# Attention phase: the forward run-maximum scan takes its input from PSUM, and the PSUM banks of the transposes are reassigned

A Trainium2 kernel in raw Bass, reviewed for correctness before it was run.

## The reference

~~~python
import numpy as np
import jax
import jax.numpy as jnp
def _softmax(x, axis=-1):
    return jax.nn.softmax(x, axis=axis)
def _gelu(x):
    return jax.nn.gelu(x, approximate=True)
def _silu(x):
    return jax.nn.silu(x)
def _sigmoid(x):
    return jax.nn.sigmoid(x)
def _layernorm(x, axis=-1, eps=1e-05):
    m = jnp.mean(x, axis=axis, keepdims=True)
    v = jnp.var(x, axis=axis, keepdims=True)
    return (x - m) / jnp.sqrt(v + eps)
def _scatter_add(tgt, idx, src, axis=0):
    return tgt.at[idx].add(src)
def _segment_sum(src, seg, n):
    return jax.ops.segment_sum(src, seg, n)
kernel_name = 'mk_gnn_preln_d2_gnn_r64_03459a'
def setup_inputs(seed: int=0):
    np.random.seed(seed)
    _w = jnp.asarray
    def _rec_inputs():
        import jax
        import jax.numpy as jnp
        _gk = jax.random.key(seed)
        x = -0.0005121 + 1.001 * jax.random.normal(jax.random.fold_in(_gk, 1), (50000, 64), jnp.float32)
        src = jax.random.randint(jax.random.fold_in(_gk, 2), (25000,), 0, 50000, jnp.int32)
        dst = jax.random.randint(jax.random.fold_in(_gk, 3), (25000,), 0, 50000, jnp.int32)
        _o = jnp.argsort(dst, stable=True)
        src = src[_o]
        dst = dst[_o]
        edge_attr_2 = jax.random.uniform(jax.random.fold_in(_gk, 12), (25000, 2), jnp.float32, 0.0, 1)
        edge_attr_3 = 0.00117183 + 1.0004 * jax.random.normal(jax.random.fold_in(_gk, 13), (25000, 3), jnp.float32)
        return (x, src, dst, edge_attr_2, edge_attr_3)
    x, src, dst, edge_attr_2, edge_attr_3 = _rec_inputs()
    def _L0_gnn_setup():
        import jax, jax.numpy as jnp
        import numpy as np
        K = 5
        def spline_conv(x, edge_index, pseudo, W, root, bias):
            N = x.shape[0]
            src, dst = (edge_index[0], edge_index[1])
            xk = jnp.einsum('ni,kio->nko', x, W)
            v = pseudo * (K - 1)
            bot = jnp.floor(v)
            frac = v - bot
            bot = bot.astype(jnp.int32)
            msg = jnp.zeros((src.shape[0], W.shape[2]), dtype=x.dtype)
            for s0 in (0, 1):
                for s1 in (0, 1):
                    b0 = frac[:, 0] if s0 else 1.0 - frac[:, 0]
                    b1 = frac[:, 1] if s1 else 1.0 - frac[:, 1]
                    basis = b0 * b1
                    idx = jnp.clip(bot[:, 0] + s0, 0, K - 1) + K * jnp.clip(bot[:, 1] + s1, 0, K - 1)
                    msg = msg + basis[:, None] * xk[src, idx]
            agg = jax.ops.segment_max(msg, dst, num_segments=N)
            agg = jnp.where(jnp.isfinite(agg), agg, jnp.zeros_like(agg))
            return agg + x @ root + bias
        key = jax.random.key(seed)
        ks = jax.random.split(key, 8)
        N, E, C = (50000, 25000, 64)
        Cin = C
        s = 1.0 / np.sqrt(25 * Cin)
        return {'x': jax.random.normal(ks[0], (N, C), dtype=jnp.float32), 'edge_index': jax.random.randint(ks[1], (2, E), 0, N, dtype=jnp.int32), 'edge_attr': jax.random.uniform(ks[2], (E, 2), dtype=jnp.float32), 'W1': jax.random.normal(ks[3], (25, C, C), dtype=jnp.float32) * s, 'root1': jax.random.normal(ks[4], (C, C), dtype=jnp.float32) / np.sqrt(C), 'bias1': jnp.zeros((C,), dtype=jnp.float32), 'W2': jax.random.normal(ks[5], (25, C, C), dtype=jnp.float32) * s, 'root2': jax.random.normal(ks[6], (C, C), dtype=jnp.float32) / np.sqrt(C), 'bias2': jnp.zeros((C,), dtype=jnp.float32)}
    _L0_gnn_all = _L0_gnn_setup()
    _L0_gnn_in = {k: v for k, v in _L0_gnn_all.items() if k in ('W1', 'root1', 'bias1', 'W2', 'root2', 'bias2')}
    del _L0_gnn_all
    def _L1_gnn_setup():
        import jax, jax.numpy as jnp
        import numpy as np
        M = 50000
        E = 12500
        C_IN = 64
        C_OUT = 64
        DIM = 3
        RADIUS = 1.0
        EPS = 1e-05
        def layer_norm(x, g, b):
            mu = jnp.mean(x, axis=-1, keepdims=True)
            var = jnp.mean((x - mu) ** 2, axis=-1, keepdims=True)
            return (x - mu) * jax.lax.rsqrt(var + EPS) * g + b
        key = jax.random.key(seed)
        ks = jax.random.split(key, 12)
        inv = 1.0 / np.sqrt(C_OUT)
        return {'source': jax.random.randint(ks[0], (E,), 0, M), 'target': jax.random.randint(ks[1], (E,), 0, M), 'features': jax.random.normal(ks[2], (M, C_IN), dtype=jnp.float32), 'hood_coords': jax.random.normal(ks[3], (E, DIM), dtype=jnp.float32), 'Wd1': jax.random.normal(ks[4], (DIM, C_OUT), dtype=jnp.float32) / np.sqrt(DIM), 'bd1': jnp.zeros((C_OUT,), jnp.float32), 'g1': jnp.ones((C_OUT,), jnp.float32), 'b1': jnp.zeros((C_OUT,), jnp.float32), 'Wd2': jax.random.normal(ks[5], (C_OUT, C_OUT), dtype=jnp.float32) * inv, 'bd2': jnp.zeros((C_OUT,), jnp.float32), 'g2': jnp.ones((C_OUT,), jnp.float32), 'b2': jnp.zeros((C_OUT,), jnp.float32), 'W1': jax.random.normal(ks[6], (C_IN, C_OUT), dtype=jnp.float32) / np.sqrt(C_IN), 'W2': jax.random.normal(ks[7], (C_IN, C_OUT), dtype=jnp.float32) / np.sqrt(C_IN), 'W3': jax.random.normal(ks[8], (C_IN, C_OUT), dtype=jnp.float32) / np.sqrt(C_IN)}
    _L1_gnn_all = _L1_gnn_setup()
    _L1_gnn_in = {k: v for k, v in _L1_gnn_all.items() if k in ('Wd1', 'bd1', 'g1', 'b1', 'Wd2', 'bd2', 'g2', 'b2', 'W1', 'W2', 'W3')}
    del _L1_gnn_all
    return {'x': x, 'src': src, 'dst': dst, 'edge_attr_2': edge_attr_2, 'edge_attr_3': edge_attr_3, 'L0_gnn_W1': _L0_gnn_in['W1'], 'L0_gnn_root1': _L0_gnn_in['root1'], 'L0_gnn_bias1': _L0_gnn_in['bias1'], 'L0_gnn_W2': _L0_gnn_in['W2'], 'L0_gnn_root2': _L0_gnn_in['root2'], 'L0_gnn_bias2': _L0_gnn_in['bias2'], 'L1_gnn_Wd1': _L1_gnn_in['Wd1'], 'L1_gnn_bd1': _L1_gnn_in['bd1'], 'L1_gnn_g1': _L1_gnn_in['g1'], 'L1_gnn_b1': _L1_gnn_in['b1'], 'L1_gnn_Wd2': _L1_gnn_in['Wd2'], 'L1_gnn_bd2': _L1_gnn_in['bd2'], 'L1_gnn_g2': _L1_gnn_in['g2'], 'L1_gnn_b2': _L1_gnn_in['b2'], 'L1_gnn_W1': _L1_gnn_in['W1'], 'L1_gnn_W2': _L1_gnn_in['W2'], 'L1_gnn_W3': _L1_gnn_in['W3']}
def reference(x, src, dst, edge_attr_2, edge_attr_3, L0_gnn_W1, L0_gnn_root1, L0_gnn_bias1, L0_gnn_W2, L0_gnn_root2, L0_gnn_bias2, L1_gnn_Wd1, L1_gnn_bd1, L1_gnn_g1, L1_gnn_b1, L1_gnn_Wd2, L1_gnn_bd2, L1_gnn_g2, L1_gnn_b2, L1_gnn_W1, L1_gnn_W2, L1_gnn_W3):
    import jax
    import jax.numpy as jnp
    def _L0_gnn_ref(x, edge_index, edge_attr, W1, root1, bias1, W2, root2, bias2):
        import jax, jax.numpy as jnp
        import numpy as np
        K = 5
        def spline_conv(x, edge_index, pseudo, W, root, bias):
            N = x.shape[0]
            src, dst = (edge_index[0], edge_index[1])
            xk = jnp.einsum('ni,kio->nko', x, W)
            v = pseudo * (K - 1)
            bot = jnp.floor(v)
            frac = v - bot
            bot = bot.astype(jnp.int32)
            msg = jnp.zeros((src.shape[0], W.shape[2]), dtype=x.dtype)
            for s0 in (0, 1):
                for s1 in (0, 1):
                    b0 = frac[:, 0] if s0 else 1.0 - frac[:, 0]
                    b1 = frac[:, 1] if s1 else 1.0 - frac[:, 1]
                    basis = b0 * b1
                    idx = jnp.clip(bot[:, 0] + s0, 0, K - 1) + K * jnp.clip(bot[:, 1] + s1, 0, K - 1)
                    msg = msg + basis[:, None] * xk[src, idx]
            agg = jax.ops.segment_max(msg, dst, num_segments=N)
            agg = jnp.where(jnp.isfinite(agg), agg, jnp.zeros_like(agg))
            return agg + x @ root + bias
        h = jax.nn.relu(spline_conv(x, edge_index, edge_attr, W1, root1, bias1))
        out = spline_conv(h, edge_index, edge_attr, W2, root2, bias2)
        return out
    def _L1_gnn_ref(source, target, features, hood_coords, Wd1, bd1, g1, b1, Wd2, bd2, g2, b2, W1, W2, W3):
        import jax, jax.numpy as jnp
        import numpy as np
        M = 50000
        E = 12500
        C_IN = 64
        C_OUT = 64
        DIM = 3
        RADIUS = 1.0
        EPS = 1e-05
        def layer_norm(x, g, b):
            mu = jnp.mean(x, axis=-1, keepdims=True)
            var = jnp.mean((x - mu) ** 2, axis=-1, keepdims=True)
            return (x - mu) * jax.lax.rsqrt(var + EPS) * g + b
        m = features.shape[0]
        x = hood_coords / RADIUS
        d = jax.nn.gelu(layer_norm(x @ Wd1 + bd1, g1, b1), approximate=False)
        d = jax.nn.gelu(layer_norm(d @ Wd2 + bd2, g2, b2), approximate=False)
        w1 = features @ W1
        w2 = features @ W2
        w3 = features @ W3
        logits = w1[target] - w2[source] + d
        seg_max = jax.ops.segment_max(logits, target, num_segments=m)
        seg_max = jnp.where(jnp.isfinite(seg_max), seg_max, 0.0)
        e = jnp.exp(logits - seg_max[target])
        denom = jax.ops.segment_sum(e, target, num_segments=m)
        a = e / denom[target]
        out = jax.ops.segment_sum(a * (w3[source] + d), target, num_segments=m)
        return out
    edge_index = jnp.stack([src, dst])
    h = jnp.maximum(_layernorm(x, axis=-1), 0.0)
    x = x + _L0_gnn_ref(h, edge_index, edge_attr_2, L0_gnn_W1, L0_gnn_root1, L0_gnn_bias1, L0_gnn_W2, L0_gnn_root2, L0_gnn_bias2)
    h = jnp.maximum(_layernorm(x, axis=-1), 0.0)
    x = x + _L1_gnn_ref(src, dst, h, edge_attr_3, L1_gnn_Wd1, L1_gnn_bd1, L1_gnn_g1, L1_gnn_b1, L1_gnn_Wd2, L1_gnn_bd2, L1_gnn_g2, L1_gnn_b2, L1_gnn_W1, L1_gnn_W2, L1_gnn_W3)
    return x
_drawn_inputs = setup_inputs
def setup_inputs(seed=0):
    import zlib
    import numpy as np
    out = dict(_drawn_inputs(seed))
    spreads = {'L0_gnn_bias1': (0.0, 0.1),
     'L0_gnn_bias2': (0.0, 0.1),
     'L1_gnn_bd1': (0.0, 0.1),
     'L1_gnn_g1': (1.0, 0.2),
     'L1_gnn_b1': (0.0, 0.1),
     'L1_gnn_bd2': (0.0, 0.1),
     'L1_gnn_g2': (1.0, 0.2),
     'L1_gnn_b2': (0.0, 0.1)}
    factors = {}
    for name, (base, spread) in spreads.items():
        noise = np.random.default_rng([zlib.crc32(name.encode()), seed]).standard_normal(out[name].shape)
        drawn = base * np.exp(spread * noise) if base else spread * noise
        out[name] = jnp.asarray(drawn.astype(out[name].dtype))
    for name, factor in factors.items():
        out[name] = (out[name] * factor).astype(out[name].dtype)
    return out
~~~

## The kernel before

This version passed the check below.

Parts that the change does not touch are left out, as marked.

~~~python
from contextlib import ExitStack
import concourse.bass as bass
from concourse import mybir
F32 = mybir.dt.float32
BF16 = mybir.dt.bfloat16
I32 = mybir.dt.int32
ALU = mybir.AluOpType
ACT = mybir.ActivationFunctionType
AX = mybir.AxisListType.X
P = 128
C = 64
K = 5
TPG = 4
EG = TPG * P
NPP = 8
NG = P * NPP
KC = 3
KO = K * C
KR = 2 * K - 1
ARENA = 15200
U = 68
ROW = 3 * U
SLOTS = 4
RESTART = -(2.0 ** 127)
SKIP = 1000000.0
EPS = 1e-5
UNROLL = 4
# ... lines 28 to 67 left out
def build(nc, a, out):
    E = a["src"].shape[0]
    N = a["x"].shape[0]
    EGROUPS = -(-E // EG)
    NGROUPS = -(-N // NG)
    assert EGROUPS == NGROUPS and EGROUPS % 2 == 1
    G = EGROUPS
    TILES = G * TPG
    MT = 2 * TPG
    MG = -(-TILES // MT)
    LAYER2 = ((0, MG - 6), (MG - 6, MG))
    TAILP = (N - (NGROUPS - 1) * NG) // NPP
# ... lines 80 to 82 left out
    REST = E % P
    with ExitStack() as ctx:
        def sb(name, shape, dt=F32):
            return ctx.enter_context(nc.sbuf_tensor(name, shape, dt))
        def sem(name):
            return ctx.enter_context(nc.semaphore(name))
        def pair(name):
            return [sem(name + "_even"), sem(name + "_odd")]
        def steps(name, names):
            return Steps(sem(name), names)
        def signals(prefix, names):
            return {n: steps(f"{prefix}_{n}", n) for n in names.split()}
        T1 = nc.dram_tensor("T1", (3 * N, U), F32, kind="Internal").ap()
        M2 = nc.dram_tensor("M2", (TILES * P + 1, C), F32, kind="Internal").ap()
        MT2 = nc.dram_tensor("MT2", (C, TILES * P), F32, kind="Internal").ap()
        B2 = nc.dram_tensor("B2", (TILES * P, 2 * C), F32, kind="Internal").ap()
        begins_d = nc.dram_tensor("begins_d", (TILES * P + 2,), BF16, kind="Internal").ap()
        ends_d = nc.dram_tensor("ends_d", (TILES * P,), BF16, kind="Internal").ap()
# ... lines 101 to 127 left out
        DT = sb("DT", [P, MG * MT // 2, P])
# ... lines 129 to 179 left out
        V = conv_mem.take([P, TPG, K * C])
        ZT = [conv_mem.take([P, K, P]) for _ in (0, 1)]
        Z = [conv_mem.take([P, TPG // 2, K * P]) for _ in (0, 1)]
        agg = [conv_mem.take([C, EG]) for _ in (0, 1)]
        ehT = conv_mem.take([P, 4 * P])
        be = [conv_mem.take([P, TPG, 2 * C]) for _ in (0, 1)]
# ... lines 186 to 191 left out
        b2 = [att_mem.take([P, TPG, 2 * C]) for _ in (0, 1)]
        runs = [att_mem.take([C, EG]) for _ in (0, 1)]
        XR, rstd = (att_mem.take([P, EG]) for _ in (0, 1))
        pp = att_mem.take([P, EG])
        full = [att_mem.take([C, EG]) for _ in (0, 1)]
        held = [att_mem.take([P, EG + 1]) for _ in (0, 1)]
        sums = [att_mem.take([P, EG]) for _ in (0, 1)]
        rec = [att_mem.take([P, TPG, C])]
        XT = [att_mem.take([P, EG]) for _ in (0, 1)]
# ... lines 201 to 212 left out
        PREP = 10
        COLS = len(turns)
        ROW_LOADS = 16 * 19
        MLP_WEIGHTS = 16 * (2 + 1 + 2 * len(mcol))
        WEIGHTS = 16 * (2 * (K + 4) + 6)
        bank = [ctx.enter_context(nc.psum_tensor(f"bank{i}", [P, 512], F32)) for i in range(8)]
# ... lines 219 to 251 left out
        def half_of(g):
            return slice(g.parity * TPG, g.parity * TPG + TPG)
        m1 = signals("mlp1", "copy turn turned product square keep var")
        m2 = signals("mlp2", "norm turn gelu product keep square var")
        m3 = signals("mlp3", "norm turn gelu")
        s_mvar, s_mroot = sem("mlp_variances"), sem("mlp_roots")
        def end_of(eng, steps_, n=G):
            eng.wait_ge(steps_.sem, n * len(steps_.names))
        def conv_sems(n):
            s = {
                "nload": pair(f"c{n}_nload"), "nstore": pair(f"c{n}_nstore"), "cut": pair(f"c{n}_cut"),
                "z": steps(f"c{n}_z", "z0 z1 z2 z3"), "turn": steps(f"c{n}_turn", "t0 t1 t2 t3"), "prod": steps(f"c{n}_prod", "m0 m1 m2 m3"),
                "zt": steps(f"c{n}_zt", "zt0 zt1 zt2 zt3"), "comb": steps(f"c{n}_comb", "v0 v1 v2 v3 pair quad msg"),
                "npe": steps(f"c{n}_npe", "nt nr"), "out": steps(f"c{n}_out", "out" if n == 1 else "acc out"),
                **signals(f"c{n}", "mt agg at row xn nts"),
            }
            if n == 1:
                s.update(signals("c1", "gidx sidx rowid esum ecen esq evar nsum ncen nsq nvar root a0r"))
                s["gathered"], s["scattered"] = pair("c1_gathered"), [sem(f"c1_scattered_{i}") for i in range(SLOTS)]
                s["xstore"] = pair("c1_xstore")
                s["norm"] = steps("c1_norm", "mean eps rstd")
            else:
                s.update(signals("c2", "h idx et ets er"))
                s["gathered"] = [sem(f"c2_gathered_{i}") for i in range(SLOTS)]
                s["gidx"] = steps("c2_gidx", "src dst")
                s["base"] = steps("c2_base", "acc out")
                s["mstore"], s["tstore"], s["bstore"] = pair("c2_mstore"), pair("c2_tstore"), pair("c2_bstore")
            return s
        cs = {1: conv_sems(1), 2: conv_sems(2)}
        at = {
            "gathered": [sem(f"a_gathered_{i}") for i in range(SLOTS)], "scattered": [sem(f"a_scattered_{i}") for i in range(SLOTS)],
            "x1": steps("a_x1", "src dst"), "rstd": steps("a_rstd", "ln exp"),
            "bload": pair("a_bload"), "rload": pair("a_rload"), "cut": [sem(f"a_cut_{i}") for i in range(SLOTS)],
            "q": steps("a_q", "q1 q2"),
            "s1": steps("a_s1", "carry max rise"), "exp": steps("a_exp", "fall p gain d0"),
            "s2": steps("a_s2", "pv scan"), "rec": steps("a_rec", "ln exp"), "fin": steps("a_fin", "y out"),
            **signals("a", "gidx sidx xt xr ce sq var xts rt full ft"),
        }
        def scatter_done(eng, s):
            for slot in range(SLOTS):
                eng.wait_ge(s["scattered"][slot], 16 * TPG * ((G + SLOTS - 1 - slot) // SLOTS))
        def stores_done(eng, sems, per=16):
            for par in (0, 1):
                eng.wait_ge(sems[par], per * ((G + 1 - par) // 2))
        @block.sync
        def _(sp):
            sp.wait_ge(s_mem, 3)
            for q, name in ((0, "src"), (1, "dst")):
                v = a[name]
                sp.dma_start(rows_i[:, q, 0:P], v[0:P * P].rearrange("(t p) -> t p", p=P)).then_inc(s_rows, 16)
                sp.dma_start(rows_i[0:FULL1, q, P:2 * P],
                             v[P * P:P * P + FULL1 * P].rearrange("(t p) -> t p", p=P)).then_inc(s_rows, 16)
                sp.dma_start(rows_i[FULL1:FULL1 + 1, q, P:P + REST],
                             v[E - REST:E].rearrange("(t p) -> t p", t=1)).then_inc(s_rows, 16)
            dst = a["dst"]
            sp.dma_start(rows_i[0:1, 2, 1:P], dst[0:P - 1].rearrange("(t p) -> t p", t=1)).then_inc(s_rows, 16)
            sp.dma_start(rows_i[1:P, 2, 0:P], dst[P - 1:P * P - 1].rearrange("(t p) -> t p", p=P)).then_inc(s_rows, 16)
            sp.dma_start(rows_i[0:FULL1, 2, P:2 * P],
                         dst[P * P - 1:P * P - 1 + FULL1 * P].rearrange("(t p) -> t p", p=P)).then_inc(s_rows, 16)
            sp.dma_start(rows_i[FULL1:FULL1 + 1, 2, P:P + REST],
                         dst[E - REST - 1:E - 1].rearrange("(t p) -> t p", t=1)).then_inc(s_rows, 16)
# ... lines 313 to 328 left out
            def load_ends(s, n):
                wait(sp, s["agg"], n - 2)
                sp.sem_inc(sp_gate, 1)
                sp.dma_start(ends_cut[n.parity][:, :],
                             ends_d[bass.ds(n.from_end(G, EG), EG)].rearrange("(a e) -> a e", a=1).broadcast_to([C, EG]))\
                    .then_inc(s["cut"][n.parity], 16)
            sp.wait_ge(s_rst, 80)
# ... lines 336 to 364 left out
            def step2(g):
                if (g - 2).within(G):
                    n = g - 2
                    wait(sp, t["row"], n)
                    sp.sem_inc(sp_gate, 1)
                    sp.dma_start(M2[bass.ds(n.from_end(G, EG, 1), EG)].rearrange("(t p) c -> p t c", p=P),
                                 srow[n.slot(SLOTS)][:, :, 0:C]).then_inc(t["mstore"][n.parity], 16)
                if (g - 1).within(G):
# ... lines 373 to 379 left out
                    wait(sp, t["xn"], n - 2)
                    sp.sem_inc(sp_gate, 1)
                    wait(sp, t["out"], n - 2, "acc")
                    sp.sem_inc(sp_gate, 1)
                    rows, p = node_rows(T1n, n)
                    sp.dma_start(nt[n.parity][0:p], rows).then_inc(t["nload"][n.parity], 16)
                if (g - 1).within(G):
                    n = g - 1
                    wait(sp, t["agg"], n)
                    sp.sem_inc(sp_gate, 1)
                    sp.dma_start(MT2[:, bass.ds(n.from_end(G, EG), EG)], agg[n.parity]).then_inc(t["tstore"][n.parity], 16)
                if (g + 1).within(G):
                    load_ends(t, g + 1)
                if g.within(G):
                    wait(sp, t["base"], g, "out")
                    sp.sem_inc(sp_gate, 1)
                    sp.dma_start(B2[bass.ds(g.from_end(G, EG), EG)].rearrange("(t p) c -> p t c", p=P),
                                 be[g.parity]).then_inc(t["bstore"][g.parity], 16)
            each(sp, step2, 1, 2)
            for name in ("mstore", "tstore", "bstore"):
                stores_done(sp, t[name])
            def step3(g):
                if (g + 2).within(G):
                    n = g + 2
                    wait(sp, at["full"], n - 2)
                    sp.sem_inc(sp_gate, 1)
                    sp.dma_start(runs[n.parity][:, :], MT2[:, bass.ds(n.times(EG), EG)]).then_inc(at["rload"][n.parity], 16)
                    wait(sp, at["s1"], n - SLOTS, "max")
                    sp.sem_inc(sp_gate, 1)
                    sp.dma_start(begins_cut[n.slot(SLOTS)][:, :],
                                 begins_d[bass.ds(n.times(EG), EG + 2)].rearrange("(a e) -> a e", a=1).broadcast_to([P, EG + 2]))\
                        .then_inc(at["cut"][n.slot(SLOTS)], 16)
                if (g + 1).within(G):
                    n = g + 1
                    wait(sp, at["x1"], n - 2, "dst")
                    sp.sem_inc(sp_gate, 1)
                    sp.dma_start(b2[n.parity], B2[bass.ds(n.times(EG), EG)].rearrange("(t p) c -> p t c", p=P))\
                        .then_inc(at["bload"][n.parity], 16)
            each(sp, step3, 2, 0, ahead=2)
        @block.gpsimd
        def _(pool):
            pool.memset(ident[:, :], 0.0).then_inc(s_id, 1)
            pool.wait_ge(s_id, 1)
            pool.affine_select(out=ident[:, :], in_=ident[:, :], compare_op=ALU.not_equal, fill=1.0, base=0,
                               pattern=[[-1, P]], channel_multiplier=1).then_inc(s_id, 1)
            pool.iota(rowI[:, :], pattern=[[P, TILES]], base=1, channel_multiplier=1).then_inc(s_iota, 1)
            pool.wait_ge(s_mem, 7)
            pool.wait_ge(s_rows, ROW_LOADS)
            for i in (0, 1):
                W = a[f"L0_gnn_W{i + 1}"]
# ... lines 430 to 446 left out
            def gather(slot, table, k, width, done):
                for j in range(TPG):
                    pool.indirect_dma_start(
                        out=gath[slot][:, j, k, 0:width], out_offset=None, in_=table,
                        in_offset=bass.IndirectOffsetOnAxis(gidx[slot][:, k * TPG + j:k * TPG + j + 1], 0),
                    ).then_inc(done[slot], 16)
            def scatter(g, s, table, bound, width):
                for j in range(TPG):
                    pool.indirect_dma_start(
                        out=table,
                        out_offset=bass.IndirectOffsetOnAxis(sidx[g.slot(SLOTS)][:, j:j + 1], 0),
                        in_=srow[g.slot(SLOTS)][:, j, 0:width], in_offset=None, bounds_check=bound, oob_is_err=False,
                    ).then_inc(s["scattered"][g.slot(SLOTS)], 16)
            s = cs[1]
            def step(g):
                if (g + 3).within(G):
                    n = g + 3
                    wait(pool, s["gidx"], n)
                    wait(pool, s["ecen"], n - 2)
                    pool.sem_inc(pool_gate, 1)
                    gather(n.parity, a["x"], 0, C, s["gathered"])
                if (g - 1).within(G):
                    n = g - 1
                    if n.h is None and n.off == 0:
                        pool.wait_ge(s_zero, 16)
                    wait(pool, s["sidx"], n)
                    wait(pool, s["rowid"], n)
                    wait(pool, s["row"], n)
# ... lines 475 to 481 left out
            def step(g):
                n = g + 3
                if n.within(G):
                    wait(pool, t["gidx"], n, "dst")
                    wait(pool, t["base"], n - SLOTS, "acc")
                    wait(pool, t["idx"], n - SLOTS)
# ... lines 488 to 494 left out
            def step(g):
                if (g + 3).within(G):
                    n = g + 3
                    wait(pool, at["gidx"], n)
                    wait(pool, at["x1"], n - SLOTS, "src")
                    pool.sem_inc(pool_gate, 1)
                    gather(n.slot(SLOTS), M2, 0, C, at["gathered"])
                if (g - 1).within(G):
                    n = g - 1
                    wait(pool, at["sidx"], n)
                    wait(pool, at["fin"], n, "out")
                    pool.sem_inc(pool_gate, 1)
# ... lines 507 to 510 left out
        def _(act):
# ... lines 512 to 531 left out
            def gidx1(g):
                wait_fill(act, cs[1]["gathered"], g - 2, 16 * TPG)
                act.activation(gidx[g.parity][:, 0:TPG], back_tiles_of(srcI, g), ACT.Copy).then_inc(cs[1]["gidx"].sem, 1)
            def gidx2(g):
                wait_fill(act, cs[2]["gathered"], g - SLOTS, 32 * TPG)
                for k, t in ((0, srcI), (1, dstI)):
                    act.activation(gidx[g.slot(SLOTS)][:, k * TPG:(k + 1) * TPG], back_tiles_of(t, g), ACT.Copy)\
                        .then_inc(cs[2]["gidx"].sem, 1)
            def hat_weights():
                for k in range(K):
# ... lines 542 to 548 left out
                act.wait_ge(s_hat, 2 * K + 2)
                act.activation(A0[:, :, K:KR], A0[:, :, 0:K - 1], ACT.Copy).then_inc(s_hat, 1)
            ZP = 80
            T1z = T1.rearrange("(p r three) u -> three p r u", p=ZP, three=3)
# ... lines 553 to 557 left out
            def step(g):
                if (g + 2).within(MG):
                    e = g + 2
                    wait(act, m1["turn"], e - 2)
                    act.activation(e3s[e.parity][:, :].rearrange("p (t c) -> p t c", c=4),
                                   E3x[:, bass.ds(e.times(MT), MT), :], ACT.Copy).then_inc(m1["copy"].sem, 1)
                if (g + 1).within(MG):
                    e = g + 1
                    wait(act, m1["turn"], e)
                    wait(act, m1["product"], e - 2)
                    act.activation(e3T[e.parity], bank[e.parity][0:4 * MT, 0:P], ACT.Copy)\
                        .then_inc(m1["turned"].sem, 1)
                if g.h is None and g.off == 0:
                    hat_weights()
                if (g - 1).within(MG):
                    e = g - 1
                    wait(act, m1["keep"], e)
                    wait(act, m1["var"], e - 2)
                    act.activation(mq[e.parity][:, :, :], mc[:, bass.ds(e.times(MT), MT), :], ACT.Square)\
                        .then_inc(m1["square"].sem, 1)
# ... lines 578 to 580 left out
            def layer2(first, last):
                def step(g):
# ... lines 583 to 588 left out
                    if g.within(last, first):
                        wait(act, m2["keep"], g)
                        wait(act, m2["var"], g - 2)
                        act.activation(mq[g.parity][:, :, :], mc[:, bass.ds(g.times(MT), MT), :], ACT.Square)\
                            .then_inc(m2["square"].sem, 1)
                each(act, step, 1, 0, last, first=first)
            layer2(*LAYER2[0])
            def conv(n):
                s = cs[n]
                def step(g):
# ... lines 599 to 607 left out
                    if n == 1 and (g - 1).within(G):
                        e = g - 1
                        wait_fill(act, s["scattered"], e - SLOTS, 16 * TPG)
                        act.activation(sidx[e.slot(SLOTS)][:, :], back_tiles_of(thirdI, e), ACT.Copy)\
                            .then_inc(s["sidx"].sem, 1)
                        act.activation(srow[e.slot(SLOTS)][:, :, C], back_tiles_of(rowI, e), ACT.Copy)\
                            .then_inc(s["rowid"].sem, 1)
                    if n == 2 and g.within(G):
# ... lines 616 to 620 left out
                    if n == 2 and g.within(G):
                        wait_fill(act, s["gathered"], g, 32 * TPG)
                        act.activation(back_tiles_of(idxI, g), gath[g.slot(SLOTS)][:, :, 0, C], ACT.Copy)\
                            .then_inc(s["idx"].sem, 1)
                    if n == 1 and (g + 2).within(G):
# ... lines 626 to 647 left out
                    if (g - 1).within(G):
# ... lines 649 to 652 left out
                        act.activation(srow[e.slot(SLOTS)][:, :, 0:C],
                                       bank[5][:, 0:TPG * C].rearrange("p (t c) -> p t c", c=C), ACT.Copy)\
                            .then_inc(s["row"].sem, 1)
                each(act, step, 3, 1, ahead=3)
# ... lines 657 to 661 left out
                wait_fill(act, cs[1]["gathered"], Group(None, G - 2 + g), 16 * TPG)
            scatter_done(act, cs[1])
            for g in range(SLOTS):
                gidx2(Group(None, g))
            layer2(*LAYER2[1])
            conv(2)
            def copy_gidx(g):
                wait_fill(act, at["gathered"], g - SLOTS, 16 * TPG)
                act.activation(gidx[g.slot(SLOTS)][:, 0:TPG], tiles_of(idxI, g), ACT.Copy).then_inc(at["gidx"].sem, 1)
            for i in range(SLOTS):
                wait_fill(act, cs[2]["gathered"], Group(None, G - SLOTS + i), 32 * TPG)
            end_of(act, cs[2]["idx"])
            for g in range(SLOTS):
                copy_gidx(Group(None, g))
            act.wait_ge(s_mvar, 2)
            act.activation(mst[:, 2, :], mst[:, 1, :], ACT.Sqrt).then_inc(s_mroot, 1)
            def step(g):
                wait(act, m3["turn"], g)
                act.activation(DT[:, bass.ds(g.times(MT // 2), MT // 2), :],
                               bank[g.parity][:, :].rearrange("p (t e) -> p t e", e=P), ACT.Gelu,
                               scale=mcol["g2"][:, :], bias=mcol["b2"][:, :]).then_inc(m3["gelu"].sem, 1)
            each(act, step, 0, 0, MG)
            act.preload_act_table_set("natural_log_exp_and_others")
            def step(g):
                if (g - 1).within(G):
                    e = g - 1
                    wait_fill(act, at["scattered"], e - SLOTS, 16 * TPG)
                    act.activation(sidx[e.slot(SLOTS)][:, :], tiles_of(outI, e), ACT.Copy).then_inc(at["sidx"].sem, 1)
                if (g - 1).within(G):
                    e = g - 1
                    wait(act, at["rt"], e)
                    wait(act, at["fin"], e - 2, "out")
                    act.activation(rec[e.parity][:, :, :], output[:, :, 0, :], ACT.Ln).then_inc(at["rec"].sem, 1)
                    wait(act, at["rec"], e, "ln")
                    act.activation(rec[e.parity][:, :, :], rec[e.parity][:, :, :], ACT.Exp, scale=-1.0)\
                        .then_inc(at["rec"].sem, 1)
                if (g + 1).within(G):
                    e = g + 1
                    wait(act, at["xt"], e)
                    wait(act, at["ce"], e - 1)
                    act.activation(XR[:, :], bank[0][:, :], ACT.Copy).then_inc(at["xr"].sem, 1)
                if (g + 3).within(G, SLOTS):
                    copy_gidx(g + 3)
                if g.within(G):
                    rise = decay = bank[2 + g.parity]
                    wait(act, at["s1"], g, "rise")
                    wait(act, at["s2"], g - 1, "scan")
                    act.activation(pp[:, :], rise[:, :], ACT.Relu, scale=-1.0).then_inc(at["exp"].sem, 1)
                    wait(act, at["exp"], g, "fall")
# ... lines 711 to 714 left out
                if (g + 1).within(G):
                    e = g + 1
                    wait(act, at["ce"], e)
                    wait(act, at["var"], e - 1)
                    act.activation(squares, bank[0][:, :], ACT.Square).then_inc(at["sq"].sem, 1)
                if (g + 1).within(G):
                    e = g + 1
                    wait(act, at["var"], e)
                    wait(act, at["xts"], e - 1)
                    act.activation(rstd[:, :], bank[7][:, :], ACT.Ln, bias=eps_col[:, :]).then_inc(at["rstd"].sem, 1)
                    wait(act, at["rstd"], e, "ln")
                    act.activation(rstd[:, :], rstd[:, :], ACT.Exp, scale=-0.5).then_inc(at["rstd"].sem, 1)
            each(act, step, 3, 1, ahead=3)
        @block.tensor
        def _(pe):
# ... lines 730 to 752 left out
            def turn_chunk(g, s, mx):
                wait(pe, s["norm"], g)
                wait(pe, s["gelu"], g - 2)
                for q in range(MT // 2):
                    tr = pe.transpose(bank[g.parity][:, q * P:q * P + P], mx[g.parity][:, q * P:q * P + P],
                                      ident[:, :])
                tr.then_inc(s["turn"].sem, 1)
            def layer2(first, last):
                def step(g):
# ... lines 762 to 773 left out
            def conv(n):
                s = cs[n]
                def turn_z(g, j):
# ... lines 777 to 782 left out
                    for c in range(chunks):
                        tr = pe.transpose(bank[j % 2][:, c * P:c * P + P],
                                          Z[g.parity][:, j // 2, (first + c) * P:(first + c + 1) * P], ident[:, :])
                    tr.then_inc(s["turn"].sem, 1)
                def product_pair(g, q):
                    def part(r, chunk, weights, rows, start, stop):
# ... lines 789 to 801 left out
                def turn_messages(e):
# ... lines 803 to 805 left out
                    for j in range(TPG):
                        tr = pe.transpose(bank[4][0:C, j * P:j * P + P], msg[:, j, :], ident[:, :])
                    tr.then_inc(s["mt"].sem, 1)
                def turn_nodes(g):
                    wait(pe, s["xn"], g)
# ... lines 811 to 815 left out
                    for q in range(4):
                        tr = pe.transpose(bank[6][:, q * P:q * P + P],
                                          nh[:, 2 * q:2 * q + 2, :].rearrange("p t c -> p (t c)"), ident[:, :])
                    tr.then_inc(s["npe"].sem, 1)
                def node_roots(g):
                    wait(pe, s["nts"], g)
# ... lines 822 to 829 left out
                def turn_ends(g):
# ... lines 831 to 833 left out
                    for j in range(TPG):
                        tr = pe.transpose(bank[6][:, j * P:j * P + P],
                                          (lnc, lnq)[g.parity][:, 2 * j:2 * j + 2, :].rearrange("p t c -> p (t c)"), ident[:, :])
                    tr.then_inc(s["et"].sem, 1)
                def end_roots(g):
                    wait(pe, s["ets"], g)
# ... lines 840 to 844 left out
                def turn_back(e):
# ... lines 846 to 848 left out
                    for j in range(TPG):
                        tr = pe.transpose(bank[5][:, j * C:j * C + C], agg[e.parity][:, j * P:j * P + P],
                                          ident[0:C, 0:C])
                    tr.then_inc(s["at"].sem, 1)
                def step(g):
                    if g.within(G):
# ... lines 855 to 890 left out
            def step(g):
                if g.within(G):
                    wait(pe, at["xts"], g)
                    for b, W in ((2, Wqk), (4, Wv)):
                        pe.matmul(bank[b + g.parity][:, :], W[:, :, :].rearrange("p t c -> p (t c)"),
                                  XT[g.parity][:, :], start=False, stop=True, skip_group_check=True)\
                            .then_inc(at["q"].sem, 1)
                if (g + 1).within(G):
                    e = g + 1
                    wait(pe, at["x1"], e, "dst")
                    wait(pe, at["xts"], e - 1)
                    pe.sem_inc(pe_gate, 1)
                    rows = x1[e.slot(SLOTS)].rearrange("p (t e) c -> p t (e c)", e=2)
                    for j in range(TPG):
                        tr = pe.transpose(bank[0][:, j * P:j * P + P], rows[:, j], ident[:, :])
                    tr.then_inc(at["xt"].sem, 1)
                    offsets(e, 2, "s2", "scan")
                    wait(pe, at["xr"], e)
                    pe.matmul(bank[0][:, :], centre[:, :], XR[:, :], start=True, stop=True).then_inc(at["ce"].sem, 1)
                    offsets(e, 4, "s2", "pv")
                    wait(pe, at["sq"], e)
                    wait(pe, at["rstd"], e - 1, "ln")
                    pe.sem_inc(pe_gate, 1)
                    pe.matmul(bank[7][:, :], means[:, :], squares, start=True, stop=True).then_inc(at["var"].sem, 1)
                if (g + 2).within(G):
                    e = g + 2
                    wait(pe, at["full"], e)
                    wait(pe, at["x1"], e - 1, "dst")
                    pe.sem_inc(pe_gate, 1)
                    for j in range(TPG):
                        tr = pe.transpose(bank[1][:, j * C:j * C + C], full[e.parity][:, j * P:j * P + P],
                                          ident[0:C, 0:C])
                    tr.then_inc(at["ft"].sem, 1)
                if g.within(G):
                    wait(pe, at["s2"], g, "scan")
                    wait(pe, at["fin"], g - 1, "y")
                    pe.sem_inc(pe_gate, 1)
                    for j in range(TPG):
                        tr = pe.transpose(bank[6][:, j * P:j * P + P], sums[g.parity][:, j * P:j * P + P],
                                          ident[:, :])
                    tr.then_inc(at["rt"].sem, 1)
            each(pe, step, 2, 0)
        @block.vector
        def _(dve):
            V_ = nc.vector
            V_.memset(pad16[:, :], 0.0)
            for t in srow:
                V_.memset(t[:, :, C:U], 0.0)
            V_.memset(rows_i[:, 0], 0).then_inc(s_mem, 1)
            V_.memset(rows_i[:, 1], int(SKIP)).then_inc(s_mem, 1)
            V_.memset(rows_i[:, 2:4], -1).then_inc(s_mem, 1)
            V_.memset(ea2[:, :, :], 0.0).then_inc(s_mem, 1)
            V_.memset(ea3[:, :, :], 0.0).then_inc(s_mem, 1)
            for t in (root[0][:, :], root[1][:, :],
                      Wd1[:, :, :], Wd2[:, :, :], Wv[:, :, :], spread[:, :, :]):
# ... lines 946 to 994 left out
            def as_chunk(t):
                return t.rearrange("p (t c) -> p t c", c=C)
            def var(g, s):
                wait(dve, s["square"], g)
                V_.tensor_reduce(mst[:, 0, bass.ds(g.times(MT), MT)], mq[g.parity][:, :, :], AX, ALU.add)\
                    .then_inc(s["var"].sem, 1)
            def roots(s, n):
                end_of(dve, s["var"], MG)
                V_.tensor_scalar(mst[:, 1, :], mst[:, 0, :], 1.0 / C, EPS, ALU.mult, ALU.add).then_inc(s_mvar, 1)
                dve.wait_ge(s_mroot, n)
# ... lines 1005 to 1035 left out
            def step(g):
# ... lines 1037 to 1040 left out
                if (g - 1).within(MG):
                    var(g - 1, m1)
                if g.h is None and g.off == 2:
                    set_up()
# ... lines 1045 to 1058 left out
            def conv(n):
                s = cs[n]
                jsum, jmean, jv, jy, jt = (jst[:, k, :] for k in range(5))
                def scaled(g):
                    wait(dve, s["norm"], g, "rstd")
                    wait(dve, s["z"], g - 1, "z3")
                    V_.tensor_tensor(a0r[:, :, :], back_tiles_of(A0, g),
# ... lines 1066 to 1122 left out
                def node_in(g):
                    if n == 1:
                        wait(dve, s["norm"], g + 1, "rstd")
                        wait(dve, s["npe"], g - 1, "nt")
                        V_.tensor_tensor(nh[:, :, :], nln[:, :, :],
# ... lines 1128 to 1242 left out
                    if now:
                        weigh(g, 3)
                    roots()
                    if now:
                        add_pairs(g)
                        add_quads(g)
                        add_last(g)
                        node_out(g)
                each(dve, step, 2, 1)
            dve.wait_ge(s_w, WEIGHTS)
            dve.wait_ge(s_hat, 2 * K + 3)
            conv(1)
            end_of(dve, cs[1]["comb"])
            layer2(*LAYER2[1])
            end_of(dve, m2["var"], MG)
            conv(2)
            roots(m2, 2)
            each(dve, lambda g: norm(g, m3, mx3), 0, 0, MG)
            V_.memset(held[1][:, EG:EG + 1], RESTART).then_inc(s_mem, 1)
            V_.memset(full[1][:, EG - 1:EG], 0.0).then_inc(s_mem, 1)
            V_.memset(sums[1][:, EG - 1:EG], 0.0).then_inc(s_mem, 1)
            dve.wait_ge(s_mem, 14)
            s1, s2, fin = at["s1"], at["s2"], at["fin"]
            def hold_full(g):
                wait_fill(dve, at["rload"], g, 16)
                wait_fill(dve, at["cut"], g, 16)
                wait(dve, at["ft"], g - 2)
                wait(dve, at["full"], g - 1)
                V_.tensor_tensor_scan(full[g.parity][:, :], begins_cut[g.slot(SLOTS)][0:C, 0:EG], runs[g.parity][:, :],
                                      full[1 - g.parity][:, EG - 1:EG], ALU.add, ALU.max).then_inc(at["full"].sem, 1)
            def x1_ends(g):
                wait_fill(dve, at["gathered"], g, 16 * TPG)
                wait_fill(dve, at["bload"], g, 16)
                X = x1[g.slot(SLOTS)].rearrange("p (t e) c -> p t e c", e=2)
                wait(dve, fin, g - SLOTS, "out")
                V_.tensor_tensor(X[:, :, 1, :], gath[g.slot(SLOTS)][:, :, 0, 0:C], b2[g.parity][:, :, 0:C], ALU.add)\
                    .then_inc(at["x1"].sem, 1)
                wait(dve, at["ft"], g)
                V_.tensor_tensor(X[:, :, 0, :], bank[1][:, 0:TPG * C].rearrange("p (t c) -> p t c", c=C),
                                 b2[g.parity][:, :, C:2 * C], ALU.add).then_inc(at["x1"].sem, 1)
            def normalise(g):
                wait(dve, at["rstd"], g, "exp")
                wait(dve, at["q"], g - 2, "q2")
                V_.scalar_tensor_tensor(out=XT[g.parity][:, :], in0=bank[0][:, :], scalar=0.0, in1=rstd[:, :],
                                        op0=ALU.max, op1=ALU.mult).then_inc(at["xts"].sem, 1)
            def next_cut(g):
                return begins_cut[g.slot(SLOTS)][:, 1:EG + 1]
            def running_max(g):
                now, before = held[g.parity], held[1 - g.parity]
                wait(dve, s1, g - 1, "rise")
                V_.tensor_copy(now[:, 0:1], before[:, EG:EG + 1]).then_inc(s1.sem, 1)
                wait(dve, s1, g, "carry")
                wait(dve, at["q"], g, "q1")
                V_.tensor_tensor_scan(now[:, 1:EG + 1], bank[2 + g.parity][:, :], next_cut(g), now[:, 0:1],
                                      ALU.max, ALU.add).then_inc(s1.sem, 1)
            def above_held(g):
                wait(dve, s1, g, "max")
                V_.tensor_tensor(bank[2 + g.parity][:, :], bank[2 + g.parity][:, :], held[g.parity][:, 0:EG], ALU.subtract)\
                    .then_inc(s1.sem, 1)
            def weigh_values(g):
                wait(dve, at["exp"], g, "p")
                wait(dve, at["q"], g, "q2")
                V_.tensor_tensor(pp[C:P, :], pp[C:P, :], bank[4 + g.parity][C:P, :], ALU.mult).then_inc(s2.sem, 1)
            def running_sums(g):
                wait(dve, s2, g, "pv")
                wait(dve, at["exp"], g, "d0")
                wait(dve, at["rt"], g - 2)
                V_.tensor_tensor_scan(sums[g.parity][:, :], bank[2 + g.parity][:, :], pp[:, :], sums[1 - g.parity][:, EG - 1:EG],
                                      ALU.mult, ALU.add).then_inc(s2.sem, 1)
            def finish(g):
# ... lines 1313 to 1337 left out
_INS = ["x", "src", "dst", "edge_attr_2", "edge_attr_3", "L0_gnn_W1", "L0_gnn_root1", "L0_gnn_bias1", "L0_gnn_W2",
        "L0_gnn_root2", "L0_gnn_bias2", "L1_gnn_Wd1", "L1_gnn_bd1", "L1_gnn_g1", "L1_gnn_b1", "L1_gnn_Wd2",
        "L1_gnn_bd2", "L1_gnn_g2", "L1_gnn_b2", "L1_gnn_W1", "L1_gnn_W2", "L1_gnn_W3"]
def kernel(**inputs):
# ... lines 1342 to 1347 left out
    for name in _INS:
        v = _np.ascontiguousarray(inputs[name])
        arrays[f"in_{name}_dram"] = v
        args[name] = nc.dram_tensor(f"in_{name}_dram", v.shape, _mybir.dt.from_np(v.dtype), kind="ExternalInput").ap()
    shape = arrays["in_x_dram"].shape
    out = nc.dram_tensor("out_0_dram", shape, _mybir.dt.float32, kind="ExternalOutput").ap()
# ... lines 1354 to 1357 left out
~~~

## The change

In the attention loop the forward scan that spreads each run's maximum (`hold_full`) read two SBUF operands, `begins_cut` and `runs`. The change has ScalarE copy each loaded `runs` block into `bank[1][0:C, :]`, so that VectorE's scan reads one operand from SBUF and one from PSUM. A new signal `run` marks that copy; it releases the `runs` buffer to the next load and starts the scan. The transposes of `full`, which used bank 1, move to bank 7 and share it with the variance matmul, behind an added wait on the `ln` step of `rstd`.

~~~diff
--- before.py
+++ after.py
@@ -284,9 +284,9 @@
             "bload": pair("a_bload"), "rload": pair("a_rload"), "cut": [sem(f"a_cut_{i}") for i in range(SLOTS)],
             "q": steps("a_q", "q1 q2"),
             "s1": steps("a_s1", "carry max rise"), "exp": steps("a_exp", "fall p gain d0"),
             "s2": steps("a_s2", "pv scan"), "rec": steps("a_rec", "ln exp"), "fin": steps("a_fin", "y out"),
-            **signals("a", "gidx sidx xt xr ce sq var xts rt full ft"),
+            **signals("a", "gidx sidx xt xr ce sq var xts rt full ft run"),
         }
         def scatter_done(eng, s):
             for slot in range(SLOTS):
                 eng.wait_ge(s["scattered"][slot], 16 * TPG * ((G + SLOTS - 1 - slot) // SLOTS))
@@ -400,9 +400,9 @@
                 stores_done(sp, t[name])
             def step3(g):
                 if (g + 2).within(G):
                     n = g + 2
-                    wait(sp, at["full"], n - 2)
+                    wait(sp, at["run"], n - 2)
                     sp.sem_inc(sp_gate, 1)
                     sp.dma_start(runs[n.parity][:, :], MT2[:, bass.ds(n.times(EG), EG)]).then_inc(at["rload"][n.parity], 16)
                     wait(sp, at["s1"], n - SLOTS, "max")
                     sp.sem_inc(sp_gate, 1)
@@ -682,8 +682,13 @@
                                scale=mcol["g2"][:, :], bias=mcol["b2"][:, :]).then_inc(m3["gelu"].sem, 1)
             each(act, step, 0, 0, MG)
             act.preload_act_table_set("natural_log_exp_and_others")
             def step(g):
+                if (g + 2).within(G):
+                    e = g + 2
+                    wait_fill(act, at["rload"], e, 16)
+                    wait(act, at["full"], e - 1)
+                    act.activation(bank[1][0:C, :], runs[e.parity][:, :], ACT.Copy).then_inc(at["run"].sem, 1)
                 if (g - 1).within(G):
                     e = g - 1
                     wait_fill(act, at["scattered"], e - SLOTS, 16 * TPG)
                     act.activation(sidx[e.slot(SLOTS)][:, :], tiles_of(outI, e), ACT.Copy).then_inc(at["sidx"].sem, 1)
@@ -915,11 +920,12 @@
                 if (g + 2).within(G):
                     e = g + 2
                     wait(pe, at["full"], e)
                     wait(pe, at["x1"], e - 1, "dst")
+                    wait(pe, at["rstd"], e - 1, "ln")
                     pe.sem_inc(pe_gate, 1)
                     for j in range(TPG):
-                        tr = pe.transpose(bank[1][:, j * C:j * C + C], full[e.parity][:, j * P:j * P + P],
+                        tr = pe.transpose(bank[7][:, j * C:j * C + C], full[e.parity][:, j * P:j * P + P],
                                           ident[0:C, 0:C])
                     tr.then_inc(at["ft"].sem, 1)
                 if g.within(G):
                     wait(pe, at["s2"], g, "scan")
@@ -1263,13 +1269,13 @@
             V_.memset(sums[1][:, EG - 1:EG], 0.0).then_inc(s_mem, 1)
             dve.wait_ge(s_mem, 14)
             s1, s2, fin = at["s1"], at["s2"], at["fin"]
             def hold_full(g):
-                wait_fill(dve, at["rload"], g, 16)
+                wait(dve, at["run"], g)
                 wait_fill(dve, at["cut"], g, 16)
                 wait(dve, at["ft"], g - 2)
                 wait(dve, at["full"], g - 1)
-                V_.tensor_tensor_scan(full[g.parity][:, :], begins_cut[g.slot(SLOTS)][0:C, 0:EG], runs[g.parity][:, :],
+                V_.tensor_tensor_scan(full[g.parity][:, :], begins_cut[g.slot(SLOTS)][0:C, 0:EG], bank[1][0:C, :],
                                       full[1 - g.parity][:, EG - 1:EG], ALU.add, ALU.max).then_inc(at["full"].sem, 1)
             def x1_ends(g):
                 wait_fill(dve, at["gathered"], g, 16 * TPG)
                 wait_fill(dve, at["bload"], g, 16)
@@ -1277,9 +1283,9 @@
                 wait(dve, fin, g - SLOTS, "out")
                 V_.tensor_tensor(X[:, :, 1, :], gath[g.slot(SLOTS)][:, :, 0, 0:C], b2[g.parity][:, :, 0:C], ALU.add)\
                     .then_inc(at["x1"].sem, 1)
                 wait(dve, at["ft"], g)
-                V_.tensor_tensor(X[:, :, 0, :], bank[1][:, 0:TPG * C].rearrange("p (t c) -> p t c", c=C),
+                V_.tensor_tensor(X[:, :, 0, :], bank[7][:, 0:TPG * C].rearrange("p (t c) -> p t c", c=C),
                                  b2[g.parity][:, :, C:2 * C], ALU.add).then_inc(at["x1"].sem, 1)
             def normalise(g):
                 wait(dve, at["rstd"], g, "exp")
                 wait(dve, at["q"], g - 2, "q2")
~~~

## The check

The check is the build for the chip, then a run in the instruction-level simulator with its race detector on. The run must end, and the outputs must be finite and agree with the reference within bounds. The ways it can end:

A. it passes
B. a data race: two accesses to the same memory (SBUF, PSUM or DRAM) that nothing orders, a PSUM bank conflict among them
C. a semaphore race: a wait that different increments can meet, or an increment or clear that is not ordered with a wait and can change what the wait sees
D. deadlock or hang: instructions wait on each other for ever, whether the build finds the cycle, the simulator stops, or the run times out
E. NaN or inf turns up in an output or on the way
F. wrong values: finite, but they differ from the reference by more than the check allows
G. a read of memory that was never written or still holds another tile's data, or an access out of bounds
H. the build refuses the kernel: no space, an operand or instruction that the hardware rules do not allow, or a check of the builder such as low-precision accumulation
I. the chip stops the program with an error

## The review, before the run

G = 49 groups, and TILES = 196 gives MG = 25. The loop starts at g = -3 on ScalarE and g = -2 on TensorE and SP.

**Bank 7, now shared by two producers.** Take TensorE in step g with e = g+1.
- Before the transposes `xt(e)` it passes `wait(pe, at["x1"], e, "dst")`, so VectorE has finished reading `ft(e)`. Only then does `var(e)` overwrite the bank.
- `ft(e+1)` follows in the same step. It waits for `x1(e)` and for the new `wait(pe, at["rstd"], e - 1, "ln")`, which here means `ln(e)`. ScalarE has therefore read the variance.
- VectorE reads `ft` after `wait(dve, at["ft"], g)`.
- `var` is `start=True` over all 512 columns, so nothing accumulates on transpose data.
- For `ft(0)` the indices are negative and nothing needs waiting for. Conv users of bank 7 lie behind the m3 `norm` and `gelu` waits of `turn_chunk`.

**Bank 1.**
- ScalarE writes `run(e)` after `full(e-1)`, and the scan reads after `wait(dve, at["run"], g)`. Both directions are closed, and the same waits keep the two engines from colliding in the bank.
- TensorE no longer writes bank 1 in this phase.
- Its last m3 write there is turn 23, which ScalarE awaited before `gelu(23)`.
- `run(0)` after `gelu(23)` is a write after a read on ScalarE itself, ordered by its FIFO queue and with `gelu(24)` between. No semaphore covers this pair, but a later write cannot pass an earlier read in a FIFO queue.

**`runs` buffers.** SP refills `runs[n.parity]` after `run(n-2)`, whose copy waited for `rload(n-2)`. Two loads never share one parity semaphore in flight.

**`begins_cut`.** The refill for n waits for `s1(n-4)` "max". That scan needs `q(n-4)`, hence `xt(n-4)`, `ft(n-4)` and `full(n-4)`. The weaker first wait on SP loses nothing.

**Deadlock, the added TensorE wait.** `ft(g+2)` already stood behind `var(g+1)`, hence behind `sq(g+1)` and the exponentials of g on ScalarE. The extra `ln(g+1)` needs only `var(g+1)`, issued just before, and `xts(g)`, which `q(g)` already awaited.

**Deadlock, the copy at the head of ScalarE's step.**
- `run(g+2)` needs `full(g+1)`. The later `rec(g-1)` already needed it, through `rt(g-1)` behind `ft(g+1)`.
- `rload(g+2)` needs `run(g)`, `s1(g-3)` and `x1(g-2)`, all older.
- The scan of m now needs ScalarE to have ended step m-3. This requires `above_held(m-3)`, `x1_ends(m-2)` and `normalise(m-3)` to precede it on VectorE.
- The VectorE step body is not shown. TensorE wants `full(g+2)` in step g, and SP loads `runs` two ahead and `b2` one ahead, so `hold_full(g+2)` sits in step g and the condition holds.
- A scan three groups ahead, placed before `above_held(g)`, would hang. This is the least trusted place.

**Start-up.** `run(0)` waits only for its load, `full(0)` follows, and `run(1)` waits for `full(0)`. `xr(0)` gets `x1(0)` from VectorE's step -1. No circle appears.

**Operands.**
- `[64, 512]` fp32 fills exactly one bank, and a ScalarE fp32 write to PSUM is legal. The Trainium skill's "PSUM — Partial Sum Buffer" allows a VectorE instruction one PSUM tensor input, and the scan has exactly one.
- All operands start at partition 0.
- `ACT.Copy` was already used after the table preload, and it keeps fp32 values.

**Counts.** `run` increments once per group. The (g+2) guard fits ScalarE's `ahead=3`. One more semaphore joins roughly 150, of the 256 on the core, of which some are reserved.

**Numerics.** The scan gets the same values, so results are unchanged.

Chances: A 87, B 4, C 1, D 4, E 0.5, F 1, G 0.5, H 1.5, I 0.5.
Forecast: A

## The result

The version failed with a data race.

~~~text
RaceCondition: Single-core race (core 0)
WRITE(bank1) without proper synchronization with prior op READ(bank1) which is Activation instruction #1282, but this WRITE is only synchronized with Activation instructions through #1281.
Prior Instruction I-3274 : ACT Activation wait:S[mlp3_turn]>=24 out=[dt.float32@DT_set+11776:[[12800, 128], [1, 512]]] in=[dt.float32@bank1_set:[[512, 128], [1, 512]], dt.float32@b2c_set:[[1, 128], [1, 1]], dt.float32@g2c_set:[[1, 128], [1, 1]], 0] func=ActivationFunctionType.Gelu  update:S[mlp3_gelu]++1
Current Instruction I-3279 : ACT Activation wait:S[a_rload_even]>=16 out=[dt.float32@bank1_set:[[512, 64], [1, 512]]] in=[dt.float32@arena_set+3072:[[15200, 64], [1, 512]], 0, 1, 0] func=ActivationFunctionType.Copy  update:S[a_run]++1
~~~

## The repair

A later version passed the same check. Against the failing version:

~~~diff
--- before.py
+++ after.py
@@ -676,18 +676,19 @@
             act.wait_ge(s_mvar, 2)
             act.activation(mst[:, 2, :], mst[:, 1, :], ACT.Sqrt).then_inc(s_mroot, 1)
             def step(g):
                 wait(act, m3["turn"], g)
                 act.activation(DT[:, bass.ds(g.times(MT // 2), MT // 2), :],
                                bank[g.parity][:, :].rearrange("p (t e) -> p t e", e=P), ACT.Gelu,
                                scale=mcol["g2"][:, :], bias=mcol["b2"][:, :]).then_inc(m3["gelu"].sem, 1)
             each(act, step, 0, 0, MG)
             act.preload_act_table_set("natural_log_exp_and_others")
+            end_of(act, m3["gelu"], MG)
             def step(g):
                 if (g + 2).within(G):
                     e = g + 2
                     wait_fill(act, at["rload"], e, 16)
                     wait(act, at["full"], e - 1)
                     act.activation(bank[1][0:C, :], runs[e.parity][:, :], ACT.Copy).then_inc(at["run"].sem, 1)
                 if (g - 1).within(G):
                     e = g - 1
                     wait_fill(act, at["scattered"], e - SLOTS, 16 * TPG)
~~~

## Why

The fault is that the first `run` copy writes bank 1 with no wait that covers ScalarE's own last read of that bank.

The reader is in the m3 loop on ScalarE. `act.activation(DT[:, bass.ds(g.times(MT // 2), MT // 2), :],` takes its input from `bank[g.parity]`. MG is 25, so g runs from 0 to 24, and bank 1 serves the odd trips, the last being 23. The message confirms this trip. It waits for `mlp3_turn` at 24, one increment per trip, and its output offset is 11776 = 23 × 4 × 128.

The writer is `act.activation(bank[1][0:C, :], runs[e.parity][:, :], ACT.Copy)`. The message shows it waiting for `a_rload_even` at 16, which is the first even load, so e = 0 at g = -2. Its other wait, `wait(act, at["full"], e - 1)`, has a negative index and asks for nothing. Both accesses cover partitions 0 to 63 and all 512 columns of bank 1.

In the code shown, ScalarE learns of its own finished work through semaphores. In `turn_chunk` TensorE runs `wait(pe, s["gelu"], g - 2)`. So turn 24 proves gelu 22 complete, and ScalarE picks that up when it waits for turn 24 before gelu 24. A turn 25 would have proved gelu 23, but the loop ends at 24. The load that releases `run(0)` comes from SP, and the tool found no newer knowledge on that path. This agrees with "only synchronized with Activation instructions through #1281", if consecutive gelus carry consecutive numbers: #1282 is gelu 23 and #1281 gelu 22. Program order on ScalarE did not count for the detector here, so it reports the write as racing with the read.

Before the change, ScalarE did not write bank 1 here in the code shown; TensorE's transposes of `full` did. Whatever ordered those behind gelu 23 was a wait on another engine, and it does not protect a ScalarE write. Which line that was is left out above.

Later trips are sound. `run(e)` waits for `full(e-1)`, and that scan waited for `run(e-1)`, so both the earlier write and its reader are done.

The repair is one line, `end_of(act, m3["gelu"], MG)`, between the two loops. Each gelu increments the semaphore once with its completion, so the wait for 25 holds ScalarE until all 25 have finished, gelu 23 included. It cannot block for ever, since all 25 increments come from instructions ahead of it in the same queue. It is a real completion wait, so it cures the ordering and does not merely silence the check.

The repair contains no other line. Since the repaired version passed, the move of the transposes to bank 7, the added `rstd` wait and the PSUM operand of the scan were not at fault. A wait for 24 gelus would also cover the reported pair (not run).

## On a chip

Harm on a chip is unlikely, though no chip run is shown. "ScalarE: Activation LUTs" of the Trainium skill gives about 93 ns of overlap between back-to-back ACTIVATEs, and by the code gelu 24, a 512-column ACTIVATE, stands between the read and the write. That the copy cannot catch up with gelu 23 is an inference from those two facts; the failure shown is the checker's.

## The review in hindsight

The review found the exact pair and let it go. It wrote: "No semaphore covers this pair, but a later write cannot pass an earlier read in a FIFO queue." It took for granted that the race detector accepts queue order on one engine, and gave B only 4.

The kernel shows the opposite habit. `end_of(act, cs[2]["idx"])` makes ScalarE wait for its own copies into `idxI` before `copy_gidx` reads them. `wait(act, at["rec"], e, "ln")` stands between two ScalarE instructions on the same buffer. `wait(dve, s1, g - 1, "rise")` makes VectorE wait for its own earlier steps before it overwrites `held`. That last one includes a write after a read.

Against this pattern, an uncovered pair on one engine should have been followed to its proof. `wait(pe, s["gelu"], g - 2)` with a last turn of 24 proves the gelus only through 22, and neither wait in front of `run(0)` adds to it. The review had already counted trip 23 and the missing semaphore, so what failed was taking queue order as enough for the check.

The other closed suspicions, on bank 7, the buffers and deadlock, are borne out by the repaired version's pass.

## What to carry to other kernels

When a change gives a PSUM bank or buffer a new writer, list the last accesses of the phase before it, and find the wait on the new writer's own engine that covers each one. Waits that protected the old writer on another engine do not carry over by themselves. Do not count on queue order within ScalarE or VectorE: here the race detector did not accept it on ScalarE, and a write after a read by the same engine needed a wait or an explicit drain too. Look hardest at the first trip, where negative indices switch waits off, and at the last trips of the loop before, where waits that lag by two leave the final accesses unproven.
